# A change to a kernel

A Trainium2 kernel in raw Bass for eight cores. Each change is traced through the code before it is run; then its result is given, and at the end why.

## The inputs

From the reference program:

~~~python
kernel_name = 'mk_prb_d1_jaxref_1024_48b3e3'
def setup_inputs(seed: int = 0):
    np.random.seed(seed)
    _w = jnp.asarray
    def _L0_attn_setup():
        import jax, jax.numpy as jnp
        import numpy as np
        B, L, D, N = (2, 2048, 1024, 16)
        H = D // N
        THETA = 10000.0
        def apply_rope(x):
            l, h = (x.shape[-2], x.shape[-1])
            freqs = THETA ** (-jnp.arange(0, h, 2, dtype=jnp.float32) / h)
            ang = jnp.arange(l, dtype=jnp.float32)[:, None] * freqs
            cos, sin = (jnp.cos(ang), jnp.sin(ang))
            x_even = x[..., 0::2]
            x_odd = x[..., 1::2]
            out_even = cos * x_even - sin * x_odd
            out_odd = sin * x_even + cos * x_odd
            return jnp.stack((out_even, out_odd), axis=-1).reshape(x.shape)
        key = jax.random.key(seed)
        ks = jax.random.split(key, 9)
        s = 0.02
        return {'x': jax.random.normal(ks[0], (B, L, D), dtype=jnp.float32), 'Wq': jax.random.normal(ks[1], (D, D), dtype=jnp.float32) * s, 'bq': jax.random.normal(ks[2], (D,), dtype=jnp.float32) * s, 'Wk': jax.random.normal(ks[3], (D, D), dtype=jnp.float32) * s, 'bk': jax.random.normal(ks[4], (D,), dtype=jnp.float32) * s, 'Wv': jax.random.normal(ks[5], (D, D), dtype=jnp.float32) * s, 'bv': jax.random.normal(ks[6], (D,), dtype=jnp.float32) * s, 'Wo': jax.random.normal(ks[7], (D, D), dtype=jnp.float32) * s, 'bo': jax.random.normal(ks[8], (D,), dtype=jnp.float32) * s, 'scale': jnp.ones((1,), dtype=jnp.float32) * H ** (-0.5)}
    _L0_attn_in = _L0_attn_setup()
    def _L0_ffn_setup():
        import jax, jax.numpy as jnp
        import numpy as np
        THRESHOLD = 0.1
        key = jax.random.key(seed)
        k1, k2, k3 = jax.random.split(key, 3)
        B, S, D, E = (4, 4096, 1024, 8)
        inputs = jax.random.normal(k1, (B, S, D), dtype=jnp.float32)
        gate_w = jax.random.normal(k2, (D, E), dtype=jnp.float32) * 0.02
        gate_b = jnp.zeros((E,), dtype=jnp.float32)
        expert_w = jax.random.normal(k3, (E, D, D), dtype=jnp.float32) * 0.02
        expert_b = jnp.zeros((E, D), dtype=jnp.float32)
        return {'inputs': inputs, 'gate_w': gate_w, 'gate_b': gate_b, 'expert_w': expert_w, 'expert_b': expert_b}
    _L0_ffn_in = _L0_ffn_setup()
    _d = {
        "L0_attn_x": _L0_attn_in["x"],
        "L0_attn_Wq": _L0_attn_in["Wq"],
        "L0_attn_bq": _L0_attn_in["bq"],
        "L0_attn_Wk": _L0_attn_in["Wk"],
        "L0_attn_bk": _L0_attn_in["bk"],
        "L0_attn_Wv": _L0_attn_in["Wv"],
        "L0_attn_bv": _L0_attn_in["bv"],
        "L0_attn_Wo": _L0_attn_in["Wo"],
        "L0_attn_bo": _L0_attn_in["bo"],
        "L0_attn_scale": _L0_attn_in["scale"],
        "L0_ffn_gate_w": _L0_ffn_in["gate_w"],
        "L0_ffn_gate_b": _L0_ffn_in["gate_b"],
        "L0_ffn_expert_w": _L0_ffn_in["expert_w"],
        "L0_ffn_expert_b": _L0_ffn_in["expert_b"],
    }
    _x0 = _d["L0_attn_x"]
    _d["L0_attn_x"] = jax.random.normal(jax.random.fold_in(jax.random.key(seed), 1), (16, 2048, 1024), dtype=_x0.dtype)
    del _x0
    return _d
~~~

## The kernel

This version passes the check below. Parts that the changes do not touch are left out, as marked.

~~~python
import numpy as np
from contextlib import ExitStack
import concourse.bass as bass
import concourse.mybir as mybir
from concourse.bass_utils import run_bass_kernel_spmd
F32 = mybir.dt.float32
BF16 = mybir.dt.bfloat16
AF = mybir.ActivationFunctionType
ALU = mybir.AluOpType
AX = mybir.AxisListType
BC = 2
L = 2048
DM = 1024
NH = 16
HD = 64
NP = 8
NWIN = 4
NT = 16
NFC = 8
NQ = 4
VW = 129
NSLOT = 160
FILL = 12
LAG_T = 2
LAG_W = 6
WIN0 = (0, 2, 6, 12)
def slot_list():
    return [(dc, win, ds) for dc in range(NP) for win in range(NWIN) for ds in range(2 * win + 2)]
def tail_steps(s):
    out = []
    lag = LAG_W if s == 0 else NT
    for k in range(NT + lag):
        if k < NT:
            out.append(("moe", 1, 7, k))
        if s == 0 and 0 <= k - LAG_T < NT:
            out.append(("ln", 0, 0, k - LAG_T))
        if k == lag - 1 and s == 0:
            out.append(("bv", 1, 0, 0))
        if 0 <= k - lag < NT:
            out.append(("wo", 1, 8, k - lag))
    if s == 0:
        for tt in range(NT):
            out.append(("v0", 0, 0, tt))
        out.append(("bv", 0, 0, 0))
    for tt in range(NT):
        out.append(("wo", 0, 8, tt))
    return out
def group_numbers():
    num = {}
    for s in range(BC):
        for icol in range(2):
            for e in range(8):
                if (icol, e) != (1, 7):
                    for tt in range(NT):
                        num[(s, icol, e, tt)] = len(num)
        for kind, icol, e, tt in tail_steps(s):
            if kind in ("moe", "wo"):
                num[(s, icol, e, tt)] = len(num)
    return num
def build_program():
    nc = bass.Bass("TRN2", target_bir_lowering=False, detect_race_conditions=False,
                   dynamic_dma_scratch_size=8192)
    def din(name, shape):
        return nc.dram_tensor(name, list(shape), F32, kind="ExternalInput").ap()
    x_d = din("x", (BC, L, DM))
    wqk_d = din("wqk", (4, 128, 4096))
    wv_d = din("wv", (128, NFC * DM))
    wex_d = din("wex", (9, 2, 128, NFC * 512))
    gw_d = din("gw", (128, 64))
# ... lines 70 to 76 left out
    idn_d = din("idn", (128, 128))
# ... lines 78 to 80 left out
    out_d = nc.dram_tensor("out", [BC, L, DM], F32, kind="ExternalOutput").ap()
    part_d = nc.dram_tensor("part", [BC, L, 512], F32, kind="Internal").ap()
    rec_d = nc.dram_tensor("rec", [BC * NP, 2 * L], BF16, kind="Internal").ap()
    es = ExitStack()
    def sb(name, shape, dt):
        return es.enter_context(nc.sbuf_tensor("s_" + name, list(shape), dt))
    def sem(name):
        return es.enter_context(nc.semaphore(name))
    xnT = sb("xnT", (128, NFC * L), BF16)
    qo = sb("qo", (128, NP * L), BF16)
    kT = sb("kT", (128, NP * L), BF16)
    kTf = kT[:, :].bitcast(F32)
    vh = sb("vh", (128, NT * NP * VW), BF16)
    R1 = sb("R1", (128, 8192), F32)
# ... lines 95 to 98 left out
    W = [sb("w0", (128, 4096), BF16), sb("w1", (128, 4096), BF16)]
    Z = sb("Z", (128, 8192), BF16)
    rb = Z[:, 4096:6144]
    SM = Z[:, 6144:8192].bitcast(F32)
    XS = sb("XS", (128, 2048), F32)
    sqb = XS[:, :].bitcast(BF16)
    XT = sb("XT", (128, 2048), BF16)
# ... lines 106 to 109 left out
    idb = sb("idb", (128, 128), BF16)
    tri = sb("tri", (128, 256), BF16)
    gws = sb("gws", (128, 64), BF16)
# ... lines 113 to 121 left out
    st12 = sb("st12", (128, 24), F32)
    mvar = sb("mvar", (128, 4), F32)
    lr1 = sb("lr1", (128, 2), F32)
    lr2 = sb("lr2", (128, 2), F32)
    rstd = sb("rstd", (128, 2), F32)
    nmr = sb("nmr", (128, 2), F32)
# ... lines 128 to 137 left out
    RS = sb("RS", (128, 64), F32)
    RR = sb("RR", (128, 32), BF16)
    P = [es.enter_context(nc.psum_tensor("P%d" % i, [128, 512], F32)) for i in range(8)]
    OA, OB = P[6], P[7]
    AI = AF.Identity
    GN = group_numbers()
    SLOTS = slot_list()
    def pt(m, kp, h):
        o = ((m % 2) * 4 + kp * 2 + h) * 512
        return Z[:, o:o + 512]
    def done_in(m):
        return range(FILL * m // 8, FILL * (m + 1) // 8)
    s_cb = sem("cb")
    s_cf = sem("cf")
    s_ms = sem("ms")
    s_wv = sem("wv_")
    s_w = [sem("wl0"), sem("wl1")]
    s_cs = sem("cs")
    s_xl = [sem("xl0"), sem("xl1")]
    s_bn = sem("bn")
    s_ag = sem("ag")
    s_ep = sem("ep")
    s_va = sem("va")
    s_rs = sem("rs")
    s_nm = sem("nm")
    s_xn = sem("xn")
    s_tp = sem("tp")
    s_xt = sem("xt")
    s_vp = sem("vp")
    s_ve = sem("ve")
# ... lines 168 to 178 left out
    s_sp = sem("sp_")
# ... lines 180 to 194 left out
    s_sc = sem("sc")
    s_ex = sem("ex")
    s_mk = sem("mk")
    s_av = sem("av")
    s_ob = sem("ob")
    s_sm = sem("sm")
    s_sd = [sem("sd0"), sem("sd1")]
    s_rr = sem("rr")
    s_rd = sem("rd")
    s_rb = sem("rb_")
    s_on = sem("on")
    s_mo = sem("mo")
    s_ac = sem("ac")
    s_ax = [sem("ax%d" % i) for i in range(4)]
    s_ps = [sem("ps0"), sem("ps1")]
# ... lines 210 to 214 left out
    def half_no(s, t, qd, half):
        return ((s * 2 + t) * NQ + qd) * 2 + half
    def item_no(s, t, qd, win):
        return ((s * 2 + t) * NQ + qd) * NWIN + win
    def load_no(s, kind, icol, e):
        if kind == "qk":
            return s * 22 + e
        return s * 22 + (4 + icol * 8 + e if e < 8 else 21 - icol)
    def win_no(s, dc, win):
        return (s * NP + dc) * NWIN + win
    def tensor_program(t):
        def transposes(s, tt):
            n = s * NT + tt
            t.wait_ge(s_xn, n + 1)
            if n >= 2:
                t.wait_ge(s_xt, n - 1)
            bank = P[2 + tt % 2][:, :].bitcast(BF16)
            for fc in range(NFC):
                mm = t.transpose(bank[:, fc * 128:(fc + 1) * 128],
                                 XT[:, (tt % 2) * 1024 + fc * 128:(tt % 2) * 1024 + (fc + 1) * 128],
                                 idb[:, :])
            mm.then_inc(s_tp, 1)
        def v_group(s, half, tt):
            g = s * 32 + half * NT + tt
            if g >= 2:
                t.wait_ge(s_ve, g - 1)
            if half == 0 and tt == 0:
                t.wait_ge(s_wv, 16 * (s + 1))
            bank = P[4 + tt % 2]
            for fc in range(NFC):
                mm = t.matmul(bank[:, 0:512], xnT[:, fc * L + tt * 128: fc * L + (tt + 1) * 128],
                              Z[:, fc * DM + half * 512: fc * DM + half * 512 + 512],
                              start=(fc == 0), stop=(fc == NFC - 1))
            mm.then_inc(s_vp, 1)
        def gate(s, tt):
            if s > 0 and tt == 0:
                t.wait_ge(s_ob, win_no(s, 0, 0))
                t.wait_ge(s_sm, win_no(s, 0, 0))
            for fc in range(NFC):
                mm = t.matmul(P[7][:, tt * 8:(tt + 1) * 8],
                              xnT[:, fc * L + tt * 128: fc * L + (tt + 1) * 128],
                              gws[:, fc * 8:(fc + 1) * 8], start=(fc == 0), stop=(fc == NFC - 1))
            if tt == NT - 1:
                mm.then_inc(s_gl, 1)
        def stats(h):
            t.wait_ge(s_sq, h + 1)
            if h > 0:
                t.wait_ge(s_sr, h)
            o = (h % 2) * 2048
            for eo in range(2):
                for w2 in range(2):
                    mm = t.matmul(P[6][32 * w2:32 * w2 + 32, 0:512], e32[:, :],
                                  sqb[:, o + eo * 1024 + w2 * 512: o + eo * 1024 + w2 * 512 + 512],
                                  start=(eo == 0), stop=(eo == 1))
            mm.then_inc(s_sp, 1)
        def wait_weights(ld):
            t.wait_ge(s_w[ld % 2], 16 * (ld // 2 + 1))
# ... lines 272 to 294 left out
        def experts(s):
            for icol in range(2):
                for e in range(8):
                    if (icol, e) != (1, 7):
                        for tt in range(NT):
                            yield from group(s, icol, e, tt)
# ... lines 301 to 314 left out
        def values(s, m):
# ... lines 316 to 332 left out
            if last:
                mm.then_inc(s_av, 1)
        t.wait_ge(s_cb, 16 * 6)
        t.wait_ge(s_ms, 3)
        for s in range(BC):
            if s == 0:
                for k in range(NT + 1):
                    if k < NT:
                        transposes(0, k)
                    if k >= 1:
                        t.wait_ge(s_xt, k)
                        v_group(0, 0, k - 1)
                        gate(0, k - 1)
# ... lines 346 to 425 left out
    def vector_program(v):
        def moments(s, tt):
            n = s * NT + tt
            xs = XS[:, (tt % 2) * 1024:(tt % 2 + 1) * 1024]
            b = tt % 2
            v.wait_ge(s_xl[b], 16 * (n // 2 + 1))
            if n >= 2:
                v.wait_ge(s_nm, n - 1)
                v.wait_ge(s_rs, n - 1)
            v.bn_stats(st12[:, b * 12:b * 12 + 6], xs[:, 0:512])
            v.bn_stats(st12[:, b * 12 + 6:b * 12 + 12], xs[:, 512:1024]).then_inc(s_bn, 1)
            v.wait_ge(s_bn, n + 1)
            v.bn_aggr(mvar[:, b * 2:b * 2 + 2], st12[:, b * 12:b * 12 + 12]).then_inc(s_ag, 1)
            v.wait_ge(s_ag, n + 1)
            v.tensor_scalar(lr1[:, b:b + 1], mvar[:, b * 2 + 1:b * 2 + 2], 1e-5, None,
                            op0=ALU.add).then_inc(s_ep, 1)
            v.wait_ge(s_ep, n + 1)
            v.reciprocal(lr2[:, b:b + 1], lr1[:, b:b + 1]).then_inc(s_va, 1)
        def shift(s, tt):
            n = s * NT + tt
            b = tt % 2
            v.wait_ge(s_rs, n + 1)
            if n >= 2:
                v.wait_ge(s_xn, n - 1)
            v.tensor_scalar(nmr[:, b:b + 1], mvar[:, b * 2:b * 2 + 1], rstd[:, b:b + 1], -1.0,
                            op0=ALU.mult, op1=ALU.mult).then_inc(s_nm, 1)
        def stat_max(h):
            tq = h // 8 % 2
            col = tq * 8 + h % 8
            v.wait_ge(s_sp, h + 1)
            if h >= 16:
                v.wait_ge(s_m2, h // 16)
            v.reduce_max(stat[:, col:col + 1], P[6][0:64, 0:512], axis=AX.X).then_inc(s_sr, 1)
        def evict(s, icol, e, tt):
            g = GN[(s, icol, e, tt)]
            a = R1[:, tt * 512:(tt + 1) * 512]
            bank = P[g % 2]
            v.wait_ge(s_mo, g + 1)
            if e == 0:
                if tt % 4 == 0:
                    v.wait_ge(s_ax[tt // 4], 64 * (2 * s + icol + 1))
            elif e < 8 or icol == 1:
                v.wait_ge(s_ac, GN[(s, icol, e - 1, tt)] + 1)
            else:
                a = kTf[:, tt * 512:(tt + 1) * 512]
                if tt % 4 == 0:
                    v.wait_ge(s_pl[tt // 4], 64 * (s + 1))
            if e < 8:
                v.scalar_tensor_tensor(a, bank[:, 0:512], wcol[:, tt * 8 + e: tt * 8 + e + 1], a,
                                       op0=ALU.mult, op1=ALU.add).then_inc(s_ac, 1)
            else:
                v.tensor_tensor(a, a, bank[:, 0:512], op=ALU.add).then_inc(s_ac, 1)
        def sums(s, dc, win):
            w = win_no(s, dc, win)
            o = (w % 2) * 512
            v.wait_ge(s_av, w + 1)
            if w >= 2:
                v.wait_ge(s_sd[w % 2], 32 * (w // 2))
            v.tensor_copy(SM[64:65, o:o + 512], OA[64:65, 0:512])
            v.tensor_copy(SM[32:64, o:o + 512], OB[32:64, 0:512]).then_inc(s_sm, 1)
        def recip(s, dc):
            w = win_no(s, dc, 3)
            p = s * NP + dc
            v.wait_ge(s_sd[0], 32 * (w // 2 + 1))
            v.wait_ge(s_sd[1], 32 * (w // 2 + 1))
            if p > 0:
                v.wait_ge(s_rd, 16 * p)
            with nc.allow_low_precision(reason="reciprocal in f32 internally, one rounding"):
                v.reciprocal(RR[:, :], RS[:, (p % 2) * 32:(p % 2) * 32 + 32]).then_inc(s_rr, 1)
        def scale_out(s, dc):
            p = s * NP + dc
            v.wait_ge(s_rb, 32 * (p + 1))
            v.wait_ge(s_ob, win_no(s, dc, 3) + 1)
            o = qo[:, dc * L:(dc + 1) * L]
            v.tensor_tensor(o, o, rb, op=ALU.mult).then_inc(s_on, 1)
        def mask(s, m, kp):
            dc, win, ds = SLOTS[m]
            kc = ds * 2 + kp
            if kc >= 4 * win:
                off = (kc - 4 * win) * 128
                v.wait_ge(s_ex, 2 * (s * NSLOT + m) + kp + 1)
                o = ((m % 2) * 4 + kp * 2) * 512
                blk = Z[:, o:o + 1024].rearrange("p (h c) -> p h c", h=2)[:, :, off:off + 128]
                v.tensor_tensor(blk, blk, tri[:, :].rearrange("p (h c) -> p h c", h=2),
                                op=ALU.mult).then_inc(s_mk, 1)
        v.memset(ones[:, :], 1.0).then_inc(s_ms, 1)
        v.memset(aug[:, :], 1.0).then_inc(s_ms, 1)
        v.wait_ge(s_ms, 3)
        v.wait_ge(s_cf, 16 * 4)
        v.wait_ge(s_cb, 16 * 6)
        for s in range(BC):
            if s == 0:
                moments(0, 0)
                for tt in range(NT):
                    if tt + 1 < NT:
                        moments(0, tt + 1)
                    shift(0, tt)
            v.wait_ge(s_cs, 32 * (s + 1))
            for tq in range(2):
# ... lines 525 to 529 left out
                for qd in range(NQ):
                    bE = bqk[:, tq * 8 + qd * 2: tq * 8 + qd * 2 + 1]
                    bO = bqk[:, tq * 8 + qd * 2 + 1: tq * 8 + qd * 2 + 2]
                    for win in range(NWIN):
                        it = item_no(s, tq, qd, win)
                        E, O = P[(it % 2) * 2], P[(it % 2) * 2 + 1]
# ... lines 536 to 606 left out
            for m in range(NSLOT):
# ... lines 608 to 617 left out
                if dc > 0:
                    if WIN0[win] + ds == 3:
                        recip(s, dc - 1)
                    if WIN0[win] + ds == 6:
                        scale_out(s, dc - 1)
            sums(s, NP - 1, NWIN - 1)
            done = 0
            for kind, icol, e, tt in tail_steps(s):
                if kind == "moe":
                    evict(s, icol, e, tt)
                    if tt == 1:
                        recip(s, NP - 1)
                    if tt == 4:
                        scale_out(s, NP - 1)
                    if s == 0:
                        moments(1, tt)
                        if tt >= 1:
                            shift(1, tt - 1)
                        if tt == NT - 1:
                            shift(1, tt)
# ... lines 638 to 643 left out
    def scalar_program(sc):
        def normalise(s, tt):
            n = s * NT + tt
            b = tt % 2
            sc.wait_ge(s_va, n + 1)
            if n >= 2:
                sc.wait_ge(s_nm, n - 1)
            sc.activation(rstd[:, b:b + 1], lr2[:, b:b + 1], AF.Sqrt).then_inc(s_rs, 1)
            sc.wait_ge(s_nm, n + 1)
            if n >= 2:
                sc.wait_ge(s_tp, n - 1)
            sc.activation(XT[:, b * 1024:(b + 1) * 1024], XS[:, b * 1024:(b + 1) * 1024], AI,
                          bias=nmr[:, b:b + 1], scale=rstd[:, b:b + 1]).then_inc(s_xn, 1)
        def spread(s, tt):
            n = s * NT + tt
            sc.wait_ge(s_tp, n + 1)
            if s > 0:
                sc.wait_ge(s_mo, GN[(s - 1, 1, 7, tt)] + 1)
            sc.activation(xnT[:, :].rearrange("p (f l) -> p f l", f=NFC)[:, :, tt * 128:(tt + 1) * 128],
                          P[2 + tt % 2][:, :].bitcast(BF16).rearrange("p (f l) -> p f l", f=NFC),
                          AI).then_inc(s_xt, 1)
        def v_out(s, half, tt):
            sc.wait_ge(s_vp, s * 32 + half * NT + tt + 1)
            src = P[4 + tt % 2][:, :].rearrange("p (c h d) -> p c h d", c=4, h=2)
            o = (tt * NP + half * 4) * VW
            dst = vh[:, o:o + 4 * VW].rearrange("p (c w) -> p c w", c=4)
            sc.activation(dst[:, :, 0:64], src[:, :, 0, :], AI)
            sc.activation(dst[:, :, 65:129], src[:, :, 1, :], AI).then_inc(s_ve, 1)
        def out_rows(s, dc, win):
            w = win_no(s, dc, win)
            sl = slice(dc * L + win * 512, dc * L + (win + 1) * 512)
            sc.wait_ge(s_av, w + 1)
            sc.activation(qo[0:64, sl], OA[0:64, 0:512], AI)
            sc.activation(qo[64:128, sl], OB[64:128, 0:512], AI).then_inc(s_ob, 1)
        sc.wait_ge(s_ms, 3)
        for s in range(BC):
            if s == 0:
                for k in range(NT + 2):
                    if k < NT:
                        normalise(0, k)
                    if 1 <= k <= NT:
                        spread(0, k - 1)
                    if k >= 2:
                        v_out(0, 0, k - 2)
            for h in range(s * 16, s * 16 + 16):
                o = (h % 2) * 2048
                sc.wait_ge(s_ro, 2 * h + 2)
                if h >= 2:
                    sc.wait_ge(s_sp, h - 1)
                sc.activation(sqb[:, o:o + 1024], stg[:, o:o + 1024], AF.Square)
                sc.activation(sqb[:, o + 1024:o + 2048], stg[:, o + 1024:o + 2048],
# ... lines 695 to 719 left out
            if s == 0:
                for k in range(NT + 1):
                    if k < NT:
# ... lines 723 to 727 left out
    def pool_program(g):
        def load(ld, src):
            g.dma_start(out=W[ld % 2][:, :], in_=src).then_inc(s_w[ld % 2], 16)
        def load_expert(s, icol, e):
            load(load_no(s, "ex", icol, e), wex_d[e, icol])
        def send_sums(s, dc, win):
            w = win_no(s, dc, win)
            p = s * NP + dc
            o = (w % 2) * 512
            g.wait_ge(s_sm, w + 1)
            if w >= 8 and win == 0:
                g.wait_ge(s_rr, p - 1)
            for h, row in ((0, 64), (1, 63)):
                c = (p % 2) * 32 + h * 16 + win * 4
                g.dma_start(out=RS[:, c:c + 4],
                            in_=SM[row:row + 1, o:o + 512].rearrange("o (p j) -> o p j", j=4)
                            ).then_inc(s_sd[w % 2], 16)
        def send_recip(s, dc):
            p = s * NP + dc
            g.wait_ge(s_rr, p + 1)
            g.dma_start(out=rec_d[p].rearrange("(c p j) -> p c j", c=8, j=4),
                        in_=RR[:, :].rearrange("p (c j) -> p c j", j=4)).then_inc(s_rd, 16)
        def spread_recip(s, dc):
            p = s * NP + dc
            g.wait_ge(s_rd, 16 * (p + 1))
            if p > 0:
                g.wait_ge(s_on, p)
            for h in range(2):
                g.dma_start(out=rb[h * 64:h * 64 + 64, :],
                            in_=rec_d[p:p + 1, h * L:(h + 1) * L].to_broadcast([64, L])
                            ).then_inc(s_rb, 16)
        g.dma_start(out=idb[:, :], in_=idn_d).then_inc(s_cb, 16)
        g.dma_start(out=Z[:, :], in_=wv_d).then_inc(s_wv, 16)
        g.memset(vh[:, 64::VW], 1.0).then_inc(s_ms, 1)
        g.dma_start(out=gws[:, :], in_=gw_d).then_inc(s_cb, 16)
        load(0, wqk_d[0])
        load(1, wqk_d[1])
        for dst, src in ((tri, tri_d), (e32, e32_d), (bvz, bvz_d), (ebx, ebx_d)):
            g.dma_start(out=dst[:, :], in_=src).then_inc(s_cb, 16)
        for s in range(BC):
            for tq in range(2):
                for qd in range(NQ):
# ... lines 770 to 782 left out
                    if qd % 2 == 1:
                        g.wait_ge(s_po, item_no(s, tq, qd, NWIN - 1) + 1)
                        if tq == 0:
                            load(load_no(s, "qk", 0, 2 + qd // 2), wqk_d[2 + qd // 2])
                        else:
                            load_expert(s, 0, qd // 2)
            for m in range(NSLOT):
                dc, win, ds = SLOTS[m]
                if ds == 0 and m > 0:
                    pd, pw, _ = SLOTS[m - 1]
                    send_sums(s, pd, pw)
                if dc > 0:
                    if WIN0[win] + ds == 4:
                        send_recip(s, dc - 1)
                    if WIN0[win] + ds == 5:
                        spread_recip(s, dc - 1)
                for k in done_in(m):
                    if k % NT == NT - 1:
                        p = k // NT
                        g.wait_ge(s_mo, GN[(s, p // 8, p % 8, NT - 1)] + 1)
                        if p + 2 < 16:
                            load_expert(s, (p + 2) // 8, (p + 2) % 8)
                        else:
                            load_expert(s, 1, 8)
            send_sums(s, NP - 1, NWIN - 1)
            send_recip(s, NP - 1)
            spread_recip(s, NP - 1)
            if s == 0:
                g.wait_ge(s_on, NP)
                g.dma_start(out=Z[:, :], in_=wv_d).then_inc(s_wv, 16)
            g.wait_ge(s_mo, GN[(s, 1, 7, NT - 1)] + 1)
            load_expert(s, 0, 8)
            if s == 0:
                g.wait_ge(s_mo, GN[(s, 1, 8, NT - 1)] + 1)
                load(22, wqk_d[0])
                g.wait_ge(s_mo, GN[(s, 0, 8, NT - 1)] + 1)
                load(23, wqk_d[1])
    def sync_program(y):
        def x_load(s, tt):
            n = s * NT + tt
            if tt >= 2:
                y.wait_ge(s_xn, n - 1)
            elif s > 0:
                y.wait_ge(s_sp, 16 * s)
            y.dma_start(out=XS[:, (tt % 2) * 1024:(tt % 2 + 1) * 1024],
                        in_=x_d[s, tt * 128:(tt + 1) * 128, :]).then_inc(s_xl[tt % 2], 16)
        def tables():
            y.dma_start(out=Ct, in_=ct_d).then_inc(s_cs, 16)
            y.dma_start(out=St, in_=st_d).then_inc(s_cs, 16)
        def acc_load(s, icol, tt):
            y.dma_start(out=R1[:, tt * 512:(tt + 1) * 512],
                        in_=x_d[s, tt * 128:(tt + 1) * 128,
                                icol * 512:(icol + 1) * 512]).then_inc(s_ax[tt // 4], 16)
        for tt in range(NT):
            x_load(0, tt)
            if tt == 1:
                for dst, src in ((bqk, bqk_d), (gbt, gb_d), (eye, eye_d), (scl, scl_d)):
                    y.dma_start(out=dst[:, :], in_=src).then_inc(s_cf, 16)
            if tt == 10:
                tables()
        for s in range(BC):
# ... lines 844 to 863 left out
            for tt in range(NT + 1):
                if tt < NT:
                    y.wait_ge(s_ac, GN[(s, 0, 7, tt)] + 1)
                    y.dma_start(out=part_d[s, tt * 128:(tt + 1) * 128, :],
                                in_=R1[:, tt * 512:(tt + 1) * 512]).then_inc(s_ps[tt % 2], 16)
                if tt >= 1:
                    y.wait_ge(s_ps[(tt - 1) % 2], 16 * (s * 8 + (tt - 1) // 2 + 1))
                    acc_load(s, 1, tt - 1)
            y.wait_ge(s_sc, 2 * NSLOT * (s + 1))
            for tt in range(NT):
                y.dma_start(out=kTf[:, tt * 512:(tt + 1) * 512],
                            in_=part_d[s, tt * 128:(tt + 1) * 128, :]).then_inc(s_pl[tt // 4], 16)
            if s == 0:
                x_load(1, 0)
                x_load(1, 1)
            for kind, icol, e, tt in tail_steps(s):
                if kind == "ln" and tt + 2 < NT:
                    x_load(1, tt + 2)
                elif kind == "v0" and tt == 0:
                    y.wait_ge(s_o1, 16 * NT)
                    tables()
                elif kind == "wo":
                    y.wait_ge(s_ac, GN[(s, icol, 8, tt)] + 1)
                    src = R1 if icol else kTf
                    y.dma_start(out=out_d[s, tt * 128:(tt + 1) * 128, icol * 512:(icol + 1) * 512],
# ... lines 889 to 899 left out
def _host_inputs(L0_attn_Wq, L0_attn_bq, L0_attn_Wk, L0_attn_bk, L0_attn_Wv,
# ... lines 901 to 903 left out
    Wq, Wk, Wv, Wo = (np.asarray(a, f32) for a in (L0_attn_Wq, L0_attn_Wk, L0_attn_Wv, L0_attn_Wo))
    bq, bk, bv, bo = (np.asarray(a, f32) for a in (L0_attn_bq, L0_attn_bk, L0_attn_bv, L0_attn_bo))
    scale = np.asarray(L0_attn_scale, f32)
# ... lines 907 to 910 left out
    def rows(qd, eo):
        return np.concatenate([(4 * qd + h) * HD + 2 * np.arange(32) + eo for h in range(4)])
    ins = {}
# ... lines 914 to 925 left out
    ins["wv"] = np.ascontiguousarray(Wv.T.reshape(NFC, 128, DM).transpose(1, 0, 2).reshape(128, NFC * DM))
# ... lines 927 to 939 left out
    ins["gb"] = np.tile(gb.reshape(1, 8), (128, 16))
# ... lines 941 to 943 left out
    ins["ct"] = np.ascontiguousarray(np.tile(np.cos(ang).astype(f32).T, (4, 1)))
    ins["stb"] = np.ascontiguousarray(np.tile(np.sin(ang).astype(f32).T, (4, 1)))
# ... lines 946 to 970 left out
~~~

## The check

Each version is built for the chip and then run in the instruction-level simulator with its race detector on. The run must end, and the outputs must be finite and agree with the reference within bounds. A version can fail by a data race, a semaphore race, a deadlock, NaN or inf, wrong values, a read of memory that it has not written, or a refusal by the build. The simulator fills memory that was never written with NaN and refuses most reads of bytes that still belong to an earlier tile.

## Change 1, to the kernel above

~~~diff
--- before.py
+++ after.py
@@ -18,12 +18,15 @@
 NT = 16
 NFC = 8
 NQ = 4
-VW = 129
+VW = 130
 NSLOT = 160
 FILL = 12
+LAG_V = 4
 LAG_T = 2
 LAG_W = 6
 WIN0 = (0, 2, 6, 12)
+def moment_slot(m):
+    return {150: 0, 152: 1, 154: 2}.get(m)
 def slot_list():
     return [(dc, win, ds) for dc in range(NP) for win in range(NWIN) for ds in range(2 * win + 2)]
 def tail_steps(s):
@@ -64,7 +67,7 @@
         return nc.dram_tensor(name, list(shape), F32, kind="ExternalInput").ap()
     x_d = din("x", (BC, L, DM))
     wqk_d = din("wqk", (4, 128, 4096))
-    wv_d = din("wv", (128, NFC * DM))
+    wv_d = din("wv", (2, 128, NFC * 512))
     wex_d = din("wex", (9, 2, 128, NFC * 512))
     gw_d = din("gw", (128, 64))
     bqk_d = din("bqk", (128, 16))
@@ -90,6 +93,7 @@
     qo = sb("qo", (128, NP * L), BF16)
     kT = sb("kT", (128, NP * L), BF16)
     kTf = kT[:, :].bitcast(F32)
+    qof = qo[:, :].bitcast(F32)
     vh = sb("vh", (128, NT * NP * VW), BF16)
     R1 = sb("R1", (128, 8192), F32)
     Ct = R1[:, 0:2048]
@@ -120,11 +124,11 @@
     eye = sb("eye", (32, 4), F32)
     scl = sb("scl", (128, 1), F32)
     st12 = sb("st12", (128, 24), F32)
-    mvar = sb("mvar", (128, 4), F32)
-    lr1 = sb("lr1", (128, 2), F32)
-    lr2 = sb("lr2", (128, 2), F32)
-    rstd = sb("rstd", (128, 2), F32)
-    nmr = sb("nmr", (128, 2), F32)
+    mvar = sb("mvar", (128, 2 * NT), F32)
+    lr1 = sb("lr1", (128, NT), F32)
+    lr2 = sb("lr2", (128, NT), F32)
+    rstd = sb("rstd", (128, NT), F32)
+    nmr = sb("nmr", (128, NT), F32)
     stat = sb("stat", (64, 16), F32)
     sthi = sb("sthi", (32, 16), F32)
     stm = sb("stm", (32, 8), F32)
@@ -145,15 +149,24 @@
     def pt(m, kp, h):
         o = ((m % 2) * 4 + kp * 2 + h) * 512
         return Z[:, o:o + 512]
+    def x_tile(s, tt):
+        if s == 0:
+            src = kTf if tt < 8 else qof
+            return src[:, (tt % 8) * 1024:(tt % 8 + 1) * 1024]
+        if tt in (0, 1, 10, 11):
+            return XS[:, (tt % 2) * 1024:(tt % 2 + 1) * 1024]
+        return kTf[:, ((tt - 2) % 10) * 1024:((tt - 2) % 10 + 1) * 1024]
     def done_in(m):
         return range(FILL * m // 8, FILL * (m + 1) // 8)
+    s_id = sem("id")
+    s_gw = sem("gw_")
     s_cb = sem("cb")
     s_cf = sem("cf")
     s_ms = sem("ms")
-    s_wv = sem("wv_")
+    s_wv = [sem("wv0"), sem("wv1")]
     s_w = [sem("wl0"), sem("wl1")]
     s_cs = sem("cs")
-    s_xl = [sem("xl0"), sem("xl1")]
+    s_x = [sem("x%d" % i) for i in range(NT)]
     s_bn = sem("bn")
     s_ag = sem("ag")
     s_ep = sem("ep")
@@ -238,12 +251,14 @@
             g = s * 32 + half * NT + tt
             if g >= 2:
                 t.wait_ge(s_ve, g - 1)
-            if half == 0 and tt == 0:
-                t.wait_ge(s_wv, 16 * (s + 1))
+            if tt == 0:
+                t.wait_ge(s_wv[half], 16 * (s + 1))
+                if half == 1:
+                    t.wait_ge(s_ve, g)
             bank = P[4 + tt % 2]
             for fc in range(NFC):
                 mm = t.matmul(bank[:, 0:512], xnT[:, fc * L + tt * 128: fc * L + (tt + 1) * 128],
-                              Z[:, fc * DM + half * 512: fc * DM + half * 512 + 512],
+                              Z[:, half * 4096 + fc * 512: half * 4096 + fc * 512 + 512],
                               start=(fc == 0), stop=(fc == NFC - 1))
             mm.then_inc(s_vp, 1)
         def gate(s, tt):
@@ -332,17 +347,20 @@
                               start=first, stop=last)
             if last:
                 mm.then_inc(s_av, 1)
-        t.wait_ge(s_cb, 16 * 6)
-        t.wait_ge(s_ms, 3)
+        t.wait_ge(s_id, 16)
         for s in range(BC):
             if s == 0:
-                for k in range(NT + 1):
+                for k in range(NT + LAG_V):
                     if k < NT:
                         transposes(0, k)
-                    if k >= 1:
-                        t.wait_ge(s_xt, k)
-                        v_group(0, 0, k - 1)
-                        gate(0, k - 1)
+                    if k == LAG_V:
+                        t.wait_ge(s_gw, 16)
+                    if k >= LAG_V:
+                        t.wait_ge(s_xt, k - LAG_V + 1)
+                        v_group(0, 0, k - LAG_V)
+                        gate(0, k - LAG_V)
+                t.wait_ge(s_cb, 16 * 4)
+                t.wait_ge(s_ms, 3)
             for tq in range(2):
                 for qd in range(NQ):
                     ld = load_no(s, "qk", 0, tq * 2 + qd // 2)
@@ -426,29 +444,32 @@
     def vector_program(v):
         def moments(s, tt):
             n = s * NT + tt
-            xs = XS[:, (tt % 2) * 1024:(tt % 2 + 1) * 1024]
+            xs = x_tile(s, tt)
             b = tt % 2
-            v.wait_ge(s_xl[b], 16 * (n // 2 + 1))
-            if n >= 2:
-                v.wait_ge(s_nm, n - 1)
-                v.wait_ge(s_rs, n - 1)
+            v.wait_ge(s_x[tt], 16 * (s + 1))
+            if s > 0 and tt == 0:
+                v.wait_ge(s_nm, NT * s)
+                v.wait_ge(s_rs, NT * s)
+                v.wait_ge(s_xn, NT * s)
             v.bn_stats(st12[:, b * 12:b * 12 + 6], xs[:, 0:512])
             v.bn_stats(st12[:, b * 12 + 6:b * 12 + 12], xs[:, 512:1024]).then_inc(s_bn, 1)
             v.wait_ge(s_bn, n + 1)
-            v.bn_aggr(mvar[:, b * 2:b * 2 + 2], st12[:, b * 12:b * 12 + 12]).then_inc(s_ag, 1)
+            v.bn_aggr(mvar[:, tt * 2:tt * 2 + 2], st12[:, b * 12:b * 12 + 12]).then_inc(s_ag, 1)
             v.wait_ge(s_ag, n + 1)
-            v.tensor_scalar(lr1[:, b:b + 1], mvar[:, b * 2 + 1:b * 2 + 2], 1e-5, None,
+            v.tensor_scalar(lr1[:, tt:tt + 1], mvar[:, tt * 2 + 1:tt * 2 + 2], 1e-5, None,
                             op0=ALU.add).then_inc(s_ep, 1)
             v.wait_ge(s_ep, n + 1)
-            v.reciprocal(lr2[:, b:b + 1], lr1[:, b:b + 1]).then_inc(s_va, 1)
+            v.reciprocal(lr2[:, tt:tt + 1], lr1[:, tt:tt + 1]).then_inc(s_va, 1)
         def shift(s, tt):
-            n = s * NT + tt
-            b = tt % 2
-            v.wait_ge(s_rs, n + 1)
-            if n >= 2:
-                v.wait_ge(s_xn, n - 1)
-            v.tensor_scalar(nmr[:, b:b + 1], mvar[:, b * 2:b * 2 + 1], rstd[:, b:b + 1], -1.0,
+            v.wait_ge(s_rs, s * NT + tt + 1)
+            v.tensor_scalar(nmr[:, tt:tt + 1], mvar[:, tt * 2:tt * 2 + 1], rstd[:, tt:tt + 1], -1.0,
                             op0=ALU.mult, op1=ALU.mult).then_inc(s_nm, 1)
+        def v_out(s, half, tt):
+            v.wait_ge(s_vp, s * 32 + half * NT + tt + 1)
+            o = (tt * NP + half * 4) * VW
+            v.tensor_copy(vh[:, o:o + 4 * VW].rearrange("p (c h w) -> p c h w", c=4, h=2)[:, :, :, 0:64],
+                          P[4 + tt % 2][:, :].rearrange("p (c h d) -> p c h d", c=4, h=2)
+                          ).then_inc(s_ve, 1)
         def stat_max(h):
             tq = h // 8 % 2
             col = tq * 8 + h % 8
@@ -510,16 +531,19 @@
                                 op=ALU.mult).then_inc(s_mk, 1)
         v.memset(ones[:, :], 1.0).then_inc(s_ms, 1)
         v.memset(aug[:, :], 1.0).then_inc(s_ms, 1)
-        v.wait_ge(s_ms, 3)
-        v.wait_ge(s_cf, 16 * 4)
-        v.wait_ge(s_cb, 16 * 6)
         for s in range(BC):
             if s == 0:
                 moments(0, 0)
-                for tt in range(NT):
-                    if tt + 1 < NT:
-                        moments(0, tt + 1)
-                    shift(0, tt)
+                moments(0, 1)
+                for k in range(NT + LAG_V + 1):
+                    if k < NT:
+                        shift(0, k)
+                    if k + 2 < NT:
+                        moments(0, k + 2)
+                    if k > LAG_V:
+                        v_out(0, 0, k - LAG_V - 1)
+                v.wait_ge(s_cf, 16 * 4)
+                v.wait_ge(s_cb, 16 * 4)
             v.wait_ge(s_cs, 32 * (s + 1))
             for tq in range(2):
                 if tq == 1:
@@ -616,25 +640,24 @@
                 for g in ready[1:]:
                     evict(s, *g)
                 if dc > 0:
-                    if WIN0[win] + ds == 3:
+                    if WIN0[win] + ds == 6:
                         recip(s, dc - 1)
-                    if WIN0[win] + ds == 6:
+                    if WIN0[win] + ds == 12:
                         scale_out(s, dc - 1)
+                if s == 0 and moment_slot(m) is not None:
+                    moments(1, moment_slot(m))
             sums(s, NP - 1, NWIN - 1)
-            done = 0
             for kind, icol, e, tt in tail_steps(s):
                 if kind == "moe":
                     evict(s, icol, e, tt)
-                    if tt == 1:
+                    if tt == (2 if s == 0 else 4):
                         recip(s, NP - 1)
-                    if tt == 4:
+                    if tt == (4 if s == 0 else 10):
                         scale_out(s, NP - 1)
                     if s == 0:
-                        moments(1, tt)
-                        if tt >= 1:
-                            shift(1, tt - 1)
-                        if tt == NT - 1:
-                            shift(1, tt)
+                        shift(1, tt)
+                        if tt + 3 < NT:
+                            moments(1, tt + 3)
                 elif kind == "wo":
                     evict(s, icol, e, tt)
                 elif kind == "bv":
@@ -642,18 +665,17 @@
                     eb = ebx[0:9, icol * 512:(icol + 1) * 512]
                     v.tensor_tensor(eb, eb, P[6][0:9, 0:512], op=ALU.add).then_inc(s_eb, 1)
     def scalar_program(sc):
+        def root(s, tt):
+            sc.wait_ge(s_va, s * NT + tt + 1)
+            sc.activation(rstd[:, tt:tt + 1], lr2[:, tt:tt + 1], AF.Sqrt).then_inc(s_rs, 1)
         def normalise(s, tt):
             n = s * NT + tt
             b = tt % 2
-            sc.wait_ge(s_va, n + 1)
-            if n >= 2:
-                sc.wait_ge(s_nm, n - 1)
-            sc.activation(rstd[:, b:b + 1], lr2[:, b:b + 1], AF.Sqrt).then_inc(s_rs, 1)
             sc.wait_ge(s_nm, n + 1)
             if n >= 2:
                 sc.wait_ge(s_tp, n - 1)
-            sc.activation(XT[:, b * 1024:(b + 1) * 1024], XS[:, b * 1024:(b + 1) * 1024], AI,
-                          bias=nmr[:, b:b + 1], scale=rstd[:, b:b + 1]).then_inc(s_xn, 1)
+            sc.activation(XT[:, b * 1024:(b + 1) * 1024], x_tile(s, tt), AI,
+                          bias=nmr[:, tt:tt + 1], scale=rstd[:, tt:tt + 1]).then_inc(s_xn, 1)
         def spread(s, tt):
             n = s * NT + tt
             sc.wait_ge(s_tp, n + 1)
@@ -664,27 +686,26 @@
                           AI).then_inc(s_xt, 1)
         def v_out(s, half, tt):
             sc.wait_ge(s_vp, s * 32 + half * NT + tt + 1)
-            src = P[4 + tt % 2][:, :].rearrange("p (c h d) -> p c h d", c=4, h=2)
             o = (tt * NP + half * 4) * VW
-            dst = vh[:, o:o + 4 * VW].rearrange("p (c w) -> p c w", c=4)
-            sc.activation(dst[:, :, 0:64], src[:, :, 0, :], AI)
-            sc.activation(dst[:, :, 65:129], src[:, :, 1, :], AI).then_inc(s_ve, 1)
+            sc.activation(vh[:, o:o + 4 * VW].rearrange("p (c h w) -> p c h w", c=4, h=2)[:, :, :, 0:64],
+                          P[4 + tt % 2][:, :].rearrange("p (c h d) -> p c h d", c=4, h=2),
+                          AI).then_inc(s_ve, 1)
         def out_rows(s, dc, win):
             w = win_no(s, dc, win)
             sl = slice(dc * L + win * 512, dc * L + (win + 1) * 512)
             sc.wait_ge(s_av, w + 1)
             sc.activation(qo[0:64, sl], OA[0:64, 0:512], AI)
             sc.activation(qo[64:128, sl], OB[64:128, 0:512], AI).then_inc(s_ob, 1)
-        sc.wait_ge(s_ms, 3)
         for s in range(BC):
             if s == 0:
-                for k in range(NT + 2):
+                root(0, 0)
+                for k in range(NT + 1):
+                    if k + 1 < NT:
+                        root(0, k + 1)
                     if k < NT:
                         normalise(0, k)
-                    if 1 <= k <= NT:
+                    if k >= 1:
                         spread(0, k - 1)
-                    if k >= 2:
-                        v_out(0, 0, k - 2)
             for h in range(s * 16, s * 16 + 16):
                 o = (h % 2) * 2048
                 sc.wait_ge(s_ro, 2 * h + 2)
@@ -718,7 +739,10 @@
                     out_rows(s, pd, pw)
             out_rows(s, NP - 1, NWIN - 1)
             if s == 0:
+                root(1, 0)
                 for k in range(NT + 1):
+                    if k + 1 < NT:
+                        root(1, k + 1)
                     if k < NT:
                         normalise(1, k)
                     if k >= 1:
@@ -730,40 +754,17 @@
             g.dma_start(out=W[ld % 2][:, :], in_=src).then_inc(s_w[ld % 2], 16)
         def load_expert(s, icol, e):
             load(load_no(s, "ex", icol, e), wex_d[e, icol])
-        def send_sums(s, dc, win):
-            w = win_no(s, dc, win)
-            p = s * NP + dc
-            o = (w % 2) * 512
-            g.wait_ge(s_sm, w + 1)
-            if w >= 8 and win == 0:
-                g.wait_ge(s_rr, p - 1)
-            for h, row in ((0, 64), (1, 63)):
-                c = (p % 2) * 32 + h * 16 + win * 4
-                g.dma_start(out=RS[:, c:c + 4],
-                            in_=SM[row:row + 1, o:o + 512].rearrange("o (p j) -> o p j", j=4)
-                            ).then_inc(s_sd[w % 2], 16)
-        def send_recip(s, dc):
-            p = s * NP + dc
-            g.wait_ge(s_rr, p + 1)
-            g.dma_start(out=rec_d[p].rearrange("(c p j) -> p c j", c=8, j=4),
-                        in_=RR[:, :].rearrange("p (c j) -> p c j", j=4)).then_inc(s_rd, 16)
-        def spread_recip(s, dc):
-            p = s * NP + dc
-            g.wait_ge(s_rd, 16 * (p + 1))
-            if p > 0:
-                g.wait_ge(s_on, p)
-            for h in range(2):
-                g.dma_start(out=rb[h * 64:h * 64 + 64, :],
-                            in_=rec_d[p:p + 1, h * L:(h + 1) * L].to_broadcast([64, L])
-                            ).then_inc(s_rb, 16)
-        g.dma_start(out=idb[:, :], in_=idn_d).then_inc(s_cb, 16)
-        g.dma_start(out=Z[:, :], in_=wv_d).then_inc(s_wv, 16)
+        def load_v(half):
+            g.dma_start(out=Z[:, half * 4096:(half + 1) * 4096], in_=wv_d[half]).then_inc(s_wv[half], 16)
+        g.dma_start(out=idb[:, :], in_=idn_d).then_inc(s_id, 16)
+        load_v(0)
+        g.dma_start(out=gws[:, :], in_=gw_d).then_inc(s_gw, 16)
         g.memset(vh[:, 64::VW], 1.0).then_inc(s_ms, 1)
-        g.dma_start(out=gws[:, :], in_=gw_d).then_inc(s_cb, 16)
         load(0, wqk_d[0])
-        load(1, wqk_d[1])
         for dst, src in ((tri, tri_d), (e32, e32_d), (bvz, bvz_d), (ebx, ebx_d)):
             g.dma_start(out=dst[:, :], in_=src).then_inc(s_cb, 16)
+        load(1, wqk_d[1])
+        load_v(1)
         for s in range(BC):
             for tq in range(2):
                 for qd in range(NQ):
@@ -787,15 +788,6 @@
                         else:
                             load_expert(s, 0, qd // 2)
             for m in range(NSLOT):
-                dc, win, ds = SLOTS[m]
-                if ds == 0 and m > 0:
-                    pd, pw, _ = SLOTS[m - 1]
-                    send_sums(s, pd, pw)
-                if dc > 0:
-                    if WIN0[win] + ds == 4:
-                        send_recip(s, dc - 1)
-                    if WIN0[win] + ds == 5:
-                        spread_recip(s, dc - 1)
                 for k in done_in(m):
                     if k % NT == NT - 1:
                         p = k // NT
@@ -804,12 +796,11 @@
                             load_expert(s, (p + 2) // 8, (p + 2) % 8)
                         else:
                             load_expert(s, 1, 8)
-            send_sums(s, NP - 1, NWIN - 1)
-            send_recip(s, NP - 1)
-            spread_recip(s, NP - 1)
             if s == 0:
+                g.wait_ge(s_av, win_no(s, NP - 1, NWIN - 1) + 1)
+                load_v(0)
                 g.wait_ge(s_on, NP)
-                g.dma_start(out=Z[:, :], in_=wv_d).then_inc(s_wv, 16)
+                load_v(1)
             g.wait_ge(s_mo, GN[(s, 1, 7, NT - 1)] + 1)
             load_expert(s, 0, 8)
             if s == 0:
@@ -819,13 +810,8 @@
                 load(23, wqk_d[1])
     def sync_program(y):
         def x_load(s, tt):
-            n = s * NT + tt
-            if tt >= 2:
-                y.wait_ge(s_xn, n - 1)
-            elif s > 0:
-                y.wait_ge(s_sp, 16 * s)
-            y.dma_start(out=XS[:, (tt % 2) * 1024:(tt % 2 + 1) * 1024],
-                        in_=x_d[s, tt * 128:(tt + 1) * 128, :]).then_inc(s_xl[tt % 2], 16)
+            y.dma_start(out=x_tile(s, tt),
+                        in_=x_d[s, tt * 128:(tt + 1) * 128, :]).then_inc(s_x[tt], 16)
         def tables():
             y.dma_start(out=Ct, in_=ct_d).then_inc(s_cs, 16)
             y.dma_start(out=St, in_=st_d).then_inc(s_cs, 16)
@@ -833,13 +819,39 @@
             y.dma_start(out=R1[:, tt * 512:(tt + 1) * 512],
                         in_=x_d[s, tt * 128:(tt + 1) * 128,
                                 icol * 512:(icol + 1) * 512]).then_inc(s_ax[tt // 4], 16)
+        def send_sums(s, dc, win):
+            w = win_no(s, dc, win)
+            p = s * NP + dc
+            o = (w % 2) * 512
+            y.wait_ge(s_sm, w + 1)
+            if w >= 8 and win == 0:
+                y.wait_ge(s_rr, p - 1)
+            for h, row in ((0, 64), (1, 63)):
+                c = (p % 2) * 32 + h * 16 + win * 4
+                y.dma_start(out=RS[:, c:c + 4],
+                            in_=SM[row:row + 1, o:o + 512].rearrange("o (p j) -> o p j", j=4)
+                            ).then_inc(s_sd[w % 2], 16)
+        def send_recip(s, dc):
+            p = s * NP + dc
+            y.wait_ge(s_rr, p + 1)
+            y.dma_start(out=rec_d[p].rearrange("(c p j) -> p c j", c=8, j=4),
+                        in_=RR[:, :].rearrange("p (c j) -> p c j", j=4)).then_inc(s_rd, 16)
+        def spread_recip(s, dc):
+            p = s * NP + dc
+            y.wait_ge(s_rd, 16 * (p + 1))
+            if p > 0:
+                y.wait_ge(s_on, p)
+            for h in range(2):
+                y.dma_start(out=rb[h * 64:h * 64 + 64, :],
+                            in_=rec_d[p:p + 1, h * L:(h + 1) * L].to_broadcast([64, L])
+                            ).then_inc(s_rb, 16)
         for tt in range(NT):
             x_load(0, tt)
-            if tt == 1:
+            if tt == 11:
+                tables()
                 for dst, src in ((bqk, bqk_d), (gbt, gb_d), (eye, eye_d), (scl, scl_d)):
                     y.dma_start(out=dst[:, :], in_=src).then_inc(s_cf, 16)
-            if tt == 10:
-                tables()
+        y.wait_ge(s_xn, NT)
         for s in range(BC):
             for tq in range(2):
                 dst = qo if tq else kT
@@ -861,25 +873,53 @@
             y.wait_ge(s_sq, 16 * (s + 1))
             for tt in range(NT):
                 acc_load(s, 0, tt)
-            for tt in range(NT + 1):
-                if tt < NT:
-                    y.wait_ge(s_ac, GN[(s, 0, 7, tt)] + 1)
-                    y.dma_start(out=part_d[s, tt * 128:(tt + 1) * 128, :],
-                                in_=R1[:, tt * 512:(tt + 1) * 512]).then_inc(s_ps[tt % 2], 16)
-                if tt >= 1:
-                    y.wait_ge(s_ps[(tt - 1) % 2], 16 * (s * 8 + (tt - 1) // 2 + 1))
-                    acc_load(s, 1, tt - 1)
+            if s == 0:
+                y.wait_ge(s_sp, 16)
+                x_load(1, 0)
+                x_load(1, 1)
+            order = [(icol, e, tt) for icol in range(2) for e in range(8) for tt in range(NT)]
+            for m in range(NSLOT):
+                dc, win, ds = SLOTS[m]
+                if ds == 0 and m > 0:
+                    pd, pw, _ = SLOTS[m - 1]
+                    send_sums(s, pd, pw)
+                if dc > 0:
+                    if WIN0[win] + ds == 0 and s == 0:
+                        y.wait_ge(s_sc, 2 * m)
+                        x_load(1, 1 + dc)
+                    if WIN0[win] + ds == 7:
+                        send_recip(s, dc - 1)
+                    if WIN0[win] + ds == 9:
+                        spread_recip(s, dc - 1)
+                if m >= 2:
+                    for k in done_in(m - 2):
+                        icol, e, tt = order[k]
+                        back = tt - 2 if (icol, e) == (0, 7) else tt + 14 if (icol, e) == (1, 0) else NT
+                        if 0 <= back < NT:
+                            y.wait_ge(s_ps[back % 2], 16 * (s * 8 + back // 2 + 1))
+                            acc_load(s, 1, back)
+                        if (icol, e) == (0, 7):
+                            y.wait_ge(s_ac, GN[(s, 0, 7, tt)] + 1)
+                            y.dma_start(out=part_d[s, tt * 128:(tt + 1) * 128, :],
+                                        in_=R1[:, tt * 512:(tt + 1) * 512]).then_inc(s_ps[tt % 2], 16)
             y.wait_ge(s_sc, 2 * NSLOT * (s + 1))
-            for tt in range(NT):
+            if s == 0:
+                x_load(1, 9)
+            send_sums(s, NP - 1, NWIN - 1)
+            send_recip(s, NP - 1)
+            spread_recip(s, NP - 1)
+            def part_load(tt):
                 y.dma_start(out=kTf[:, tt * 512:(tt + 1) * 512],
                             in_=part_d[s, tt * 128:(tt + 1) * 128, :]).then_inc(s_pl[tt // 4], 16)
             if s == 0:
-                x_load(1, 0)
-                x_load(1, 1)
+                for tt in range(10, NT):
+                    y.wait_ge(s_xn, NT + tt - 9)
+                    x_load(1, tt)
+                y.wait_ge(s_xn, 2 * NT)
+            for tt in range(NT):
+                part_load(tt)
             for kind, icol, e, tt in tail_steps(s):
-                if kind == "ln" and tt + 2 < NT:
-                    x_load(1, tt + 2)
-                elif kind == "v0" and tt == 0:
+                if kind == "v0" and tt == 0:
                     y.wait_ge(s_o1, 16 * NT)
                     tables()
                 elif kind == "wo":
@@ -923,7 +963,7 @@
                 bqk[:, tq * 8 + qd * 2 + eo] = b[idx]
     ins["wqk"] = wqk
     ins["bqk"] = bqk
-    ins["wv"] = np.ascontiguousarray(Wv.T.reshape(NFC, 128, DM).transpose(1, 0, 2).reshape(128, NFC * DM))
+    ins["wv"] = np.ascontiguousarray(Wv.T.reshape(NFC, 128, 2, 512).transpose(2, 1, 0, 3).reshape(2, 128, NFC * 512))
     wex = np.zeros((9, 2, 128, NFC * 512), f32)
     for e in range(9):
         m = ew[e] if e < 8 else Wo.T
~~~

### Trace

1. The diff, hunk by hunk.
- `VW` 129 to 130; `LAG_V`, `moment_slot`; `wv_d` becomes two halves.
- `qof` is an f32 view of `qo`; `mvar` gets two columns per tile, `lr1`, `lr2`, `rstd`, `nmr` one.
- `x_tile` places x in `kTf`, `qof` and `XS`; semaphores `s_id`, `s_gw`, two `s_wv`, sixteen `s_x`.
- Tensor: V weights read at `half * 4096 + fc * 512`, V delayed by 4 tiles, `s_cb`/`s_ms` waits moved after that loop.
- Vector: `moments`/`shift` waits change, a new `v_out`, later `recip`/`scale_out`, three sample-1 moments inside attention.
- Scalar: `root` split off, `s_ms` wait dropped, `v_out` one instruction.
- Pool: sums/reciprocal traffic leaves; V loads split.
- Sync: takes that traffic, x prefetch, interleaved part stores; host `wv` layout.

2. V layout. Each pair has 130 columns, viewed as `h=2`, `w=65`. Head 0 goes to 0..63, head 1 to 65..128; the ones are at 64 through `64::VW`. Column 129 is never written. A 128-wide operand from column 1 ends at 128 and puts the ones in row 63, which matches `SM[63]`. The slices in `values` are left out, so whether any reaches 129 is not shown.

3. Is the pool memset of `vh` unordered with vector `v_out`? Tensor's `s_ms` wait now comes after the prologue loop and vector's is dropped, so no chain orders them. The bytes are disjoint: 64 + 130i against 65j + 0..63. The passing code already let strided `spread` writes run beside `v_group` reads of other columns in the same span, so interleaved strides alone are no conflict. `values` comes after tensor's `s_ms` wait of 3.

4. V weights. Host gives [half, p, fc, 512], and the read at `half*4096+fc*512` agrees. The load casts f32 to bf16, and stays on Pool, where the Trainium skill requires casting DMAs. `s_wv[half]` reaches 16, then 32. The second `load_v(0)` waits for the final `s_av`, after which `pt` (0..4095) is dead; `load_v(1)` waits `s_on >= 8`, which follows the `rb` read and, through `recip`, both `s_sd` waits covering `SM`.

5. Could `s_ve` be met by increments of two engines? Vector supplies 1..16 and scalar the rest. At half 1, tile 0, g = 16, tensor waits `s_ve >= 16` before its group; scalar's first increment needs `s_vp >= 17`. They are separated.

6. First prologue, for deadlock. Vector runs moments 0 and 1, then shift k, moments k+2, v_out k-5. Scalar runs root k+1, normalise k, spread k-1. At k=5 vector wants `s_vp >= 1`: tensor at its k=4 issues transposes(4), needing normalise(4), which needs shift(4) and root(5), hence moments(5), issued at vector k=3. All are earlier. Last: k=20 takes v_out(15), and tensor's last trip k=19 issues it. Tensor's `s_xt >= 16` there also frees P2/P3 for the projections.

7. Moved waits. `s_cb` now counts tri, e32, bvz and ebx: 64. `idb` has `s_id`, `gws` has `s_gw` at k=4, before gate(0). Vector no longer waits on `s_ms`, but projection results come after tensor's wait. Do later vector writes of `aug` rely on the dropped wait? That code is not shown; anything after a projection eviction is ordered.

8. Statistics. `st12` slot b is reused after `s_ag` of n-2 has been waited. In sample 1, moments(1,0) waits `s_nm`, `s_rs`, `s_xn >= 16`, covering old reads of mvar, lr2, rstd and nmr. root(1,0) follows through `s_va`. normalise's `s_nm` implies `s_rs`, since shift waited on it.

9. x places, sample 0: tiles 0..7 in `kTf`, 8..15 in `qof`, 8 x 1024 f32 each, exactly full. Sync waits `s_xn >= 16` before its shown kT/qo writes. Sample 1: tiles 2..9 go to slots 0..7, 12..15 to 0..3, and 0, 1, 10, 11 to XS. `x_load(1, 1+dc)` writes slot dc-1 after `s_sc >= 2*m`, m being the first slot of dc: dc=1 writes slot 0 at m=20, after scores through 19. Tile 9 waits for all 320. Whether scores confine themselves to their dc's block is in omitted lines; the kT shape is NP blocks of L. XS loads follow `s_sp >= 16`, so `sqb` is done.

10. Refill: tile 10 waits `s_xn >= 17`, tile 0 normalised, same XS half; tile 11 waits 18; tile 12 waits 19, tile 2, slot 0; tile 15 waits 22, tile 5, slot 3. `part_load` waits 32. Each write follows the reader it replaces.

11. Attention on sync: can it deadlock with vector? Sums of the previous dc go at index 0, recip at 6, send at 7, spread at 9, scale_out at 12. Sync at slot m waits only for evictions of `done_in(m-2)`. Part tile tt at k=112+tt first waits store tt-2, then stores, one in flight per parity. Loads 14 and 15 come at k=128 and 129 (sync slots near 87..88), while eviction (1,0,12), k=140, lies near vector slot 93. The dependency points backwards. Vector's precise `ready` lag is omitted, but any lag of one or two slots keeps recip at 6 behind the send at 0.

12. Tail, sample 0. Vector at tt: eviction, recip at 2, scale_out at 4, shift tt, moments tt+3. At tt=7 moments(1,10) needs tile 10, loaded after spread_recip and normalise 0, both already possible. At tt=12 moments(1,15) needs normalise 5. Tensor `ln` k-2 needs shift k-2. `wo` begins at k=6, after scale_out. Sync's wait for 32 precedes output stores, but vector's icol-1 `wo` evictions shown do not wait on those stores, and icol-0 ones come after all 16 tiles. No cycle appears.

13. Operands on sync: RS/SM are f32, RR/rec/rb bf16, so there is no cast. Growth is 256 bytes in vh plus 336 in statistics; a total cannot be formed with lines omitted. Seventeen more semaphores remain modest against the 256 on the core, of which some are reserved.

14. Forecast: no fault follows from the printed lines. The riskiest new access is x prefetch over live `kT`, closed by `y.wait_ge(s_sc, 2 * m)`; the remaining doubt is hidden use of `VW` and space. A pass is expected.

Verdict before the run: it passes the check (chance of passing: 80 in 100).

### Result

The version passed the check. It also gave the right result on a Trainium2 chip.

## Why change 1 passed

A near version failed with a data race:

~~~text
RaceCondition: Single-core race (core 0)
WRITE(s_XS) without proper synchronization with prior op READ(s_XS) which is PE instruction #953, but this WRITE is only synchronized with PE instructions through #952. The current op is SDMA packets on HWDGE queue of SP (qSPDynamicHW) engines 0,1,2,3,4,5,6,7,8,9,10,11,12,13,14,15 (#166 on engine 0).
Prior Instruction I-1126 :  PE Matmult out=[dt.float32@P6_set:[[512, 32], [1, 512]]] in=[dt.bfloat16@s_XS_set:[[4096, 128], [1, 512]], dt.bfloat16@s_e32_set:[[32, 128], [1, 32]]] start_tensor_calc=True stop_tensor_calc=False tile_size=(128, 32) tile_position=(0, 0) 
[cut]
~~~

From that version to this one:

~~~diff
--- before.py
+++ after.py
@@ -875,4 +875,5 @@
                 acc_load(s, 0, tt)
             if s == 0:
+                y.wait_ge(s_sp, 16)
                 x_load(1, 0)
                 x_load(1, 1)
@@ -894,16 +895,12 @@
                     for k in done_in(m - 2):
                         icol, e, tt = order[k]
+                        back = tt - 2 if (icol, e) == (0, 7) else tt + 14 if (icol, e) == (1, 0) else NT
+                        if 0 <= back < NT:
+                            y.wait_ge(s_ps[back % 2], 16 * (s * 8 + back // 2 + 1))
+                            acc_load(s, 1, back)
                         if (icol, e) == (0, 7):
                             y.wait_ge(s_ac, GN[(s, 0, 7, tt)] + 1)
                             y.dma_start(out=part_d[s, tt * 128:(tt + 1) * 128, :],
                                         in_=R1[:, tt * 512:(tt + 1) * 512]).then_inc(s_ps[tt % 2], 16)
-                        if (icol, e) == (1, 0) and tt < 2:
-                            tt += 14
-                        elif (icol, e) == (0, 7) and tt >= 2:
-                            tt -= 2
-                        else:
-                            continue
-                        y.wait_ge(s_ps[tt % 2], 16 * (s * 8 + tt // 2 + 1))
-                        acc_load(s, 1, tt)
             y.wait_ge(s_sc, 2 * NSLOT * (s + 1))
             if s == 0:
@@ -917,5 +914,5 @@
             if s == 0:
                 for tt in range(10, NT):
-                    y.wait_ge(s_xn, NT + (tt - 9 if tt < 12 else tt - 9))
+                    y.wait_ge(s_xn, NT + tt - 9)
                     x_load(1, tt)
                 y.wait_ge(s_xn, 2 * NT)
~~~

The easiest place to break was the early prefetch of sample 1 into `XS`. `sqb` is a bf16 view of the same bytes, and TensorE's `stats` matmuls read it.

Sync's earlier `y.wait_ge(s_sq, 16 * (s + 1))` says, likely, only that the squares are written; the increment stands in left-out lines. Scalar's wait `s_sp >= h - 1` reaches 14 at h = 15, so it covers `stats` 0 to 13. Only `y.wait_ge(s_sp, 16)` covers `stats(14)` and `stats(15)`. In the kernel before the change, `x_load` carried that wait itself for the first two tiles of sample 1.

The near version lacked the line. Its message names an SP-queue DMA write of `s_XS` against a PE matmul reading `s_XS` with `e32`, ordered only through PE #952 while the read is #953. The read is likely the first matmul of `stats(14)` and the write `x_load(1, 0)`. The rule comes from the message and code: an overwrite must be ordered after the reader's completion, which, for readers on another engine, the producer's increment shows only if the producer had waited for them.

The second hunk moves the wait for store `tt - 2` ahead of store `tt`, so each `s_ps` has one store in flight. The Trainium skill warns that two DMAs sharing a semaphore can fill the count early. That order alone was not run. The third hunk is the same arithmetic.

The trace in hindsight. Step 9 decided it: "XS loads follow `s_sp >= 16`, so `sqb` is done" is the condition that the near version lacked. Step 11 also closed the second differing place: "one in flight per parity". Recounted and right: slots 87 and 88 for loads 14 and 15, tile 15 waiting for 22, 256 plus 336 bytes, seventeen semaphores.

Step 14 named the `kT` prefetch as riskiest; the near run points to `XS` instead.

Steps 2, 7, 9 and 11 leaned on left-out lines: column 129, `aug`, the kT blocks of scores, the `ready` lag. Step 13 left the space total open. The build settles space; the simulator pass finds no fault in the others for this run, and the right chip result shows no visible harm.

To carry over. When a DMA prefetch into a buffer with an aliased view is moved earlier, check that its queue waits on the last reader's semaphore (`s_sp`), not only on the producer's (`s_sq`). When successive stores share a completion semaphore (`s_ps`) and a reload waits on it, check that the reload's wait comes before the next store on it.
